# A change to a kernel

A Trainium2 kernel in raw Bass. Each change is traced through the code before it is run; then its result is given, and at the end why.

## The inputs

From the reference program:

~~~python
kernel_name = 'mk_cond_resid_d4_seqx_r4_2d7332'
~~~

The reference program's inputs, by name, type and shape:

~~~text
x: float32 [64, 64, 256]
cond_2048: float32 [64, 512]
L0_cond_q_weight: float32 [256, 256]
L0_cond_k_weight: float32 [256, 256]
L0_cond_v_weight: float32 [256, 256]
L0_cond_w_weight: float32 [256, 256]
L0_cond_u_weight: float32 [256, 256]
L1_cond_q_weight: float32 [256, 256]
L1_cond_k_weight: float32 [256, 256]
L1_cond_v_weight: float32 [256, 256]
L1_cond_w_weight: float32 [256, 256]
L1_cond_u_weight: float32 [256, 256]
L2_cond_W_in: float32 [1024, 256]
L2_cond_W_conv: float32 [512, 1, 4]
L2_cond_b_conv: float32 [512]
L2_cond_ln_g: float32 [512]
L2_cond_ln_b: float32 [512]
L2_cond_W_xproj: float32 [48, 512]
L2_cond_W_dt: float32 [16, 16]
L2_cond_b_dt: float32 [16]
L2_cond_A_log: float32 [16]
L2_cond_D: float32 [512]
L2_cond_W_out: float32 [256, 512]
L3_cond_W_in: float32 [1024, 256]
L3_cond_W_conv: float32 [512, 1, 4]
L3_cond_b_conv: float32 [512]
L3_cond_ln_g: float32 [512]
L3_cond_ln_b: float32 [512]
L3_cond_W_xproj: float32 [48, 512]
L3_cond_W_dt: float32 [16, 16]
L3_cond_b_dt: float32 [16]
L3_cond_A_log: float32 [16]
L3_cond_D: float32 [512]
L3_cond_W_out: float32 [256, 512]
~~~

## The kernel

This version passes the check below. Parts that the changes do not touch are left out, as marked.

~~~python
# ... lines 1 to 3 stand in the diff
from contextlib import ExitStack
B, S, H, DI, N = 64, 64, 256, 512, 16
HEADS = 16
HD = H // HEADS
P = 128
GB = P // N
G = B // GB
TOK = GB * S
HC, DC = H // P, DI // P
TT = TOK // P
LAYERS = 2
QW = 4
PASSES = G // QW
# ... lines 17 to 31 stand in the diff
def cond_resid_kernel(nc, xT, condT, attw, win, wconv, chan, wxp, wdt, dtv, wout, dskip,
                      ident_d, sel_d, masks_d, rowmask_d, out):
    f32, bf16 = mybir.dt.float32, mybir.dt.bfloat16
    ALU, ACT, AX = mybir.AluOpType, mybir.ActivationFunctionType, mybir.AxisListType
    ds = bass.ds
    def scratch(name, shape, dt):
        return nc.dram_tensor(name, shape, dt, kind="Internal").ap()
    xn_d = scratch("xn_d", (G, P, DC, TOK), f32)
    sg_d = scratch("sg_d", (G, P, DC, TOK), f32)
    xpart_d = scratch("xpart_d", (G, PARTS, GB, S * DI), bf16)
    bpart_d = scratch("bpart_d", (PARTS, (B * S + 1) * NB), bf16)
    kpart_d = scratch("kpart_d", (PARTS, G, S, GB, N), bf16)
# ... lines 44 to 50 stand in the diff
        def sem(name):
            return es.enter_context(nc.semaphore(name))
        def sb(name, shape, dt=f32, where=None):
            return (where or es).enter_context(nc.sbuf_tensor(name, shape, dt))
# ... lines 55 to 61 stand in the diff
        rowmask = sb("rowmask", [P, GB], bf16)
        ones_h = sb("ones_h", [P, P])
# ... lines 64 to 70 stand in the diff
        bmask = masks[:, 4:12]
# ... lines 72 to 74 left out
        dco = sb("dco", [P, LAYERS * 5, HC, B], where=att)
        qk_t = sb("qk_t", [P, LAYERS * HC, B], where=att)
# ... lines 77 to 82 stand in the diff
        xs = sb("xs", [P, HC, TOK], where=att)
# ... lines 84 to 104 left out
        ssm = ExitStack()
# ... lines 106 to 112 left out
        A01 = sb("A01", [N, 1], where=ssm)
        Wo = sb("Wo", [P, DC, H], where=ssm)
        Dsk = sb("Dsk", [P, DC, 1], where=ssm)
# ... lines 116 to 126 stand in the diff
        xp = sb("xp", [P, DC, GB, S + 3], where=front)
# ... lines 128 to 157 left out
        tvr = sb("tvr", [P, TT, 34], where=front)
# ... lines 159 to 169 stand in the diff
        scan.close()
        post = ExitStack()
        yt = sb("yt", [P, 2, TT, DI], where=post)
# ... lines 173 to 176 left out
        (ld, cst, csq_r) = [sem(n) for n in ("loaded", "constants", "condsq_ready")]
        (wsq_r, dco_mm, dco_e, dco_r, tab_r) = [sem(n) for n in
            ("att_wsq", "dcoef_mm", "dcoef_squares", "dcoef_ready", "tables_ready")]
        (xs_r, mean_r, xm_r, sq_r, var_r, rstd_r, xn_r) = [sem(n) for n in
            ("xs_ready", "mean_ready", "xm_ready", "sq_ready", "var_ready", "rstd_ready", "xn_ready")]
        (q_mm, k_mm, v_mm, q_r, k_r, v_r, vs_r) = [sem(n) for n in
            ("q_mm", "k_mm", "v_mm", "q_ready", "k_ready", "v_ready", "vscaled_ready")]
        (vt_mm, vbd_r, sc_mm, max_r, sub_r, exp_r, sum_r, rcp_r, pn_r, pe_r) = [sem(n) for n in
# ... lines 185 to 189 left out
        (sw_in, tA_r, A_r, xr_mm, g_mm, xp_r, sgt_r, sg_r, sg_st, acc_r, cv_r, th_r, z_r) = [sem(n) for n in
            ("ssm_weights", "tanhA", "A_ready", "xr_mm", "gate_mm", "xp_ready", "gate_tanh", "gate_ready",
             "gate_stored", "acc_ready", "conv_ready", "tanh_ready", "z_ready")]
        (zm_mm, zc_r, zq_r, zv_mm, zr_r, xg_r, xf_r, xf_st, x2_r, nrm_mm, xw_mm, rt_r) = [sem(n) for n in
            ("zmean_mm", "zc_ready", "zsq_ready", "zvar_mm", "zrstd_ready", "xgain_ready", "xnorm_ready",
             "xnorm_stored", "xnsq_ready", "norm_mm", "xproj_mm", "tok_recip")]
        (mn_r, dts_r, dt2_mm, dtt_r, am_r, C_r, Bd_r, pk_mm, n2_r, pick_s, pick_st) = [sem(n) for n in
            ("minnorm", "dt_copied", "dt2_mm", "dt_tanh", "decay_ready", "C_ready", "Bd_ready", "pick_mm",
             "n2_ready", "pick_ready", "pick_stored")]
        (tok_mm, tv_s, tv_st, xt_mm, xh_r, xr1_r, xmi_r, xlo_r, xq_st) = [sem(n) for n in
            ("tok_mm", "tok_step", "tok_stored", "xturn_mm", "xhi_ready", "xrest_ready", "xmid_ready",
             "xlo_ready", "xparts_stored")]
        dlg_r, dco_g, rg_r, zg_r, ng_r, mm_r = [sem(n) for n in
            ("dcoef_log", "dcoef_guess", "rstd_guess", "zrstd_guess", "norm_guess", "minnorm_ready")]
        zero_st = sem("zero_stored")
        w_in = [sem(f"att_weights{n}") for n in range(LAYERS)]
        w_use = sem("att_weights_in_use")
        so_in = sem("ssm_out_weights")
        cond_in = sem("cond_loaded")
        x_in = [sem("x_first"), sem("x_rest")]
        passed = sem("wait_passed")
        set_r = sem("scan_set")
# ... lines 212 to 235 stand in the diff
            return m[:, r, :, :].rearrange("p j (e k) -> p j e k", k=S)[:, :, 4:8, :]
        def diag_of(m, h):
            v = m[:, h, :, :].rearrange("p g (u r) -> p g u r", r=GB)
            return v[:, :, 0:CH * CH:CH + 1, :]
        @block.sync
        def _(sp):
# ... lines 242 to 246 left out
            sp.dma_start(X[:, 0, :, :], xT[:, 0]).then_inc(x_in[0], 16)
# ... lines 248 to 254 stand in the diff
            sp.wait_ge(zero_st, 16 * (PARTS + 1))
            sp.wait_ge(w_use, LAYERS)
            def load_front(n):
                for dst, src in ((Win, win), (Wc, wconv), (Ch, chan), (Wx, wxp)):
                    sp.dma_start(dst[:, :, :], src[ds(n, 1)].rearrange("a p c o -> p (a c) o")).then_inc(sw_in, 16)
                for dst, src in ((Wdt, wdt), (dtp, dtv)):
# ... lines 261 to 267 stand in the diff
                    sp.dma_start(dst[:, :, :], src[ds(l, 1)].rearrange("a p c o -> p (a c) o")).then_inc(so_in, 16)
                def store_gate(n, g):
                    sp.wait_ge(sg_r, n * DC + DC)
                    sp.dma_start(sg_d[ds(g, 1)].rearrange("a p c t -> p (a c) t"), sg[:, :, :]).then_inc(sg_st, 16)
                def store_x(it, g):
                    sp.wait_ge(xf_r, it * DC + DC)
                    sp.dma_start(xn_d[ds(g, 1)].rearrange("a p c t -> p (a c) t"), z[:, :, :]).then_inc(xf_st, 16)
                def store_scan(it, g, ps):
# ... lines 276 to 295 left out
                    for j, src in enumerate((xh, xmi, xlo)):
                        sp.dma_start(xpart_d[ds(g, 1), j].rearrange("a (k b) (t c) -> (a b t) k c", k=TT, c=DI),
                                     src[:, :, :]).then_inc(xq_st, 16)
                def stored(groups):
                    n = l * G + groups + 1
                    for landed, dmas in ((pick_st, 2), (tv_st, TV_STORES), (xq_st, 3)):
                        sp.wait_ge(landed, n * (16 * dmas))
                        alone(sp)
                def load_tables(ps):
# ... lines 305 to 336 stand in the diff
                store_gate(l * G, 0)
                with sp.Fori(0, QW) as g:
# ... lines 339 to 343 left out
                with sp.Fori(QW, G - 1) as g:
                    store_x(l * G + g, g)
                    store_gate(l * G + g + 1, g + 1)
# ... lines 347 to 396 stand in the diff
                        load_gate(g2 * 2 + u + 2, u)
                        load_y(g2 * 2 + u + 2, u)
            with sp.Fori(0, G) as g:
# ... lines 400 to 404 left out
        def _(pl):
            pl.memset(ones_h[:, :], 1.0 / H).then_inc(cst, 1)
            pl.memset(ones_d[:, :], 1.0 / DI).then_inc(cst, 1)
            pl.memset(ones_n[:, :], 1.0).then_inc(cst, 1)
# ... lines 409 to 418 stand in the diff
                    pl.wait_ge(v_r, it * 2 + 2)
                    pl.wait_ge(tab_r, l * 2 + 2)
                    pl.tensor_tensor(vsc[:, :, :].rearrange("p c (b t) -> p c b t", t=S), vTd[:, :, :, 0, :],
                                     vs_t[:, ds(l * HC, HC), ds(g * GB, GB)].unsqueeze(3).broadcast_to([P, HC, GB, S]),
                                     ALU.mult).then_inc(vs_r, 1)
                    for r in range(2):
                        pl.wait_ge(rcp_r, it * 2 + r + 1)
                        pl.tensor_tensor(late_half(pn, r), late_half(ex, r), rs[:, r, :].rearrange("p (j e) -> p j e", j=4)[:, :, 4:8]
                                         .unsqueeze(3).broadcast_to([P, 4, 4, S]), ALU.mult).then_inc(pn_r, 1)
                    pl.wait_ge(t2_r, it * 2 + 2)
# ... lines 429 to 438 stand in the diff
                def last_parts(it):
                    pl.wait_ge(xq_st, it * 48 + 48)
                    for k in range(TT):
                        pl.wait_ge(xmi_r, it * TT + k + 1)
                        pl.tensor_tensor(xlo[:, k, :], xr1[:, k, :], xmi[:, k, :], ALU.subtract).then_inc(xlo_r, 1)
                def stage(ps, c2, h):
# ... lines 445 to 516 stand in the diff
                act.activation(Wsq[:, l * 5:l * 5 + 5, :, :], Wl[:, l * 5:l * 5 + 5, :, :], ACT.Square).then_inc(wsq_r, 1)
# ... lines 518 to 520 left out
            act.activation(dco[:, :, :, :].rearrange("p w c b -> p (w c b)"), dlg[:, :, :].rearrange("p l f -> p (l f)"), ACT.Exp,
                           scale=-0.5).then_inc(dco_g, 1)
            act.wait_ge(ld, 16 * 4)
            with act.Fori(0, LAYERS) as l:
# ... lines 525 to 578 left out
                with act.Fori(0, G - 1) as g:
# ... lines 580 to 588 stand in the diff
            act.sem_inc(tv_st, TV_STORES * 16)
            act.sem_inc(xq_st, 48)
            with act.Fori(0, LAYERS) as l:
# ... lines 592 to 595 left out
                def tap(n):
                    for m in range(DC):
                        act.wait_ge(xp_r, n * DC + m + 1)
                        act.activation(acc[:, m, :].rearrange("p (b t) -> p b t", t=S), xp[:, m, :, 3:3 + S], ACT.Identity,
                                       scale=Wc[:, m, 3:4], bias=Ch[:, m, 0:1]).then_inc(acc_r, 1)
# ... lines 601 to 613 left out
                def body(it, ahead):
# ... lines 615 to 642 left out
                    act.wait_ge(xq_st, it * 48 + 48)
# ... lines 644 to 656 left out
                squares(l * G)
# ... lines 658 to 674 stand in the diff
                for m in range(HC):
                    if free:
                        free(m)
                    for c in range(HC):
# ... lines 679 to 685 stand in the diff
                for w in range(5):
# ... lines 687 to 696 left out
            with pe.Fori(0, LAYERS) as l:
# ... lines 698 to 797 left out
                with pe.Fori(0, G - 1) as g:
# ... lines 799 to 806 stand in the diff
                alone(pe)
# ... lines 808 to 821 left out
                def body(it, g, ahead):
# ... lines 823 to 862 left out
                    for i, (src, off) in enumerate(((Bd, 0), (am, 0), (Bd, 1), (am1, 0), (Cn, 0))):
                        for k in range(TT):
                            c0 = (i * TT + k) * N
# ... lines 866 to 874 left out
                pe.wait_ge(xr1_r, l * (G * TT) + G * TT + TT)
# ... lines 876 to 927 stand in the diff
                    alone(pe)
                    pe.wait_ge(po_in[u], (l * (G // 2) + n2) * 64 + 64)
# ... lines 930 to 952 left out
        def _(v):
# ... lines 954 to 1073 left out
            v.sem_inc(po_done, 1)
# ... lines 1075 to 1083 stand in the diff
                v.tensor_scalar(A01[:, :], tA[:, :], -0.01, None, ALU.mult).then_inc(A_r, 1)
# ... lines 1085 to 1090 left out
                def embed(n, g):
                    for m in range(DC):
                        v.wait_ge(xr_mm, n * DC + m + 1)
                        v.tensor_tensor(xp[:, m, :, 3:3 + S], tiled(PS[:, m, :]), by_batch(cond, m, g), ALU.add).then_inc(xp_r, 1)
# ... lines 1095 to 1119 left out
                def body(it, g, ahead):
# ... lines 1121 to 1170 left out
                    v.tensor_tensor(tvr[:, :, :], tv[:, :, :], tvp[:, 0, :, :], ALU.subtract).then_inc(tv_s, 1)
# ... lines 1172 to 1174 left out
                    v.tensor_tensor(tvp[:, 2, :, :], tvr[:, :, :], tvp[:, 1, :, :], ALU.subtract).then_inc(tv_s, 1)
# ... lines 1176 to 1180 left out
                with v.Fori(0, G - 1) as g:
                    body(l * G + g, g, True)
                body(l * G + G - 1, G - 1, False)
# ... lines 1184 to 1223 stand in the diff
                    v.wait_ge(po_in[u], (l * (G // 2) + n2) * 64 + 64)
                    for m in range(DC):
                        v.wait_ge(po_mm, it * DC + m + 1)
                        v.scalar_tensor_tensor(out=yf[:, m, :], in0=xnp[:, u, m, :], scalar=Dsk[:, m, :], in1=PS[:, m, :],
                                               op0=ALU.mult, op1=ALU.add).then_inc(yf_r, 1)
                        v.wait_ge(yf_r, it * DC + m + 1 + DC)
                        v.tensor_tensor(yg[:, u, m, :], yf[:, m, :], sgp[:, u, m, :], ALU.mult).then_inc(yg_r, 1)
# ... lines 1231 to 1245 left out
def kernel(**inputs):
# ... lines 1247 to 1268 left out
    p = np.arange(P)
    arrays["ident"] = np.eye(P, dtype=np.float32)
# ... lines 1271 to 1277 stand in the diff
    feed, args = {}, []
    for name in ("xT", "condT", "attw", "win", "wconv", "chan", "wxp", "wdt", "dtv", "wout", "dskip", "ident", "sel", "masks", "rowmask"):
        arr = np.ascontiguousarray(arrays[name])
# ... lines 1281 to 1286 left out
~~~

## The check

Each version is built for the chip and then run in the instruction-level simulator with its race detector on. The run must end, and the outputs must be finite and agree with the reference within bounds. A version can fail by a data race, a semaphore race, a deadlock, NaN or inf, wrong values, a read of memory that it has not written, or a refusal by the build. The simulator fills memory that was never written with NaN and refuses most reads of bytes that still belong to an earlier tile. The race detector takes semaphore waits and drains, with what follows from them, as order. Queue order serves between TensorE's matmuls and transposes, except in the row-tile case below; on another engine it does not order a compute instruction's write after an earlier compute instruction's read, whatever the distance. It also counts as data races, when nothing orders them, two engines on one PSUM bank and 32-partition quadrant, reads included; two matmuls from different row tiles of one tiling mode into one bank and quadrant; and two Pool instructions in which different Q7 cores both read or both write the same 16 partitions, the cores being counted from each operand's start partition. A wait on an engine's compute instruction covers its earlier compute instructions. Most reads of SBUF or PSUM bytes last written under another tensor's name are refused, padding included.

## Change 1, to the kernel above

~~~diff
--- before.py
+++ after.py
@@ -1,3 +1,4 @@
+import math
 import numpy as np
 import concourse.bass as bass
 from concourse import mybir
@@ -17,15 +18,19 @@
 CH = 4
 CHUNKS = S // CH
 PARTS = 3
-XROWS = PARTS * PARTS * GB
+SPREAD = 4
+XROWS = SPREAD * PARTS * GB
 CROW = XROWS
 KROWS = CROW + PARTS
+XB, XT = 4, 2
+HALVES = S // XT
+ONE_PAIR = 1.0 + 0x3F80 / 2 ** 23
 STRIP = (2 * CH - 1) * GB
 MID = (CH - 1) * GB
 NB = N + 1
 CLIP = 10.0
 EPS_IN, EPS_DM = 1e-5, 1e-8
-TABLES = PARTS * PARTS + 3
+TABLES = PARTS * PARTS + 2
 SSM_LOADS = 6
 LN_EXP_SET = 6
 LEAST = 1e-18
@@ -44,7 +49,7 @@
     kap_d = scratch("kap_d", (PASSES, PARTS, S + 1, QW, GB), bf16)
     cc_d = scratch("cc_d", (G, P, S + 1), f32)
     a_d = scratch("a_d", (G, P, S), f32)
-    y_d = scratch("y_d", (G, GB, S + 1, DI), f32)
+    y_d = scratch("y_d", (CHUNKS, G, CH * GB, DI), f32)
     es = ExitStack()
     with es:
         es.enter_context(nc.allow_non_contiguous_dma(reason="a few short columns for each group"))
@@ -55,7 +60,6 @@
         PS = es.enter_context(nc.psum_tensor("PS", [P, 8, 512], f32))
         X = sb("X", [P, G, HC, TOK])
         cond = sb("cond", [P, DC, B])
-        condsq = sb("condsq", [P, DC, B])
         ident = sb("ident", [P, P])
         sel = sb("sel", [N, GB, P])
         masks = sb("masks", [P, 12])
@@ -64,7 +68,6 @@
         ones_d = sb("ones_d", [P, P])
         ones_n = sb("ones_n", [P, N])
         zero_b = sb("zero_b", [P, QW * GB], bf16)
-        one_b = sb("one_b", [P, DI], bf16)
         eps = sb("eps", [P, 3])
         par = [masks[:, 0:1], masks[:, 1:2]]
         half = masks[:, 2:4]
@@ -77,6 +80,7 @@
         vs_t = sb("vs_t", [P, LAYERS * HC, B], where=att)
         dsq = sb("dsq", [P, LAYERS, 5 * HC * B], where=att)
         setup = ExitStack()
+        condsq = sb("condsq", [P, DC, B], where=setup)
         Wsq = sb("Wsq", [P, LAYERS * 5, HC, H], where=setup)
         dlg = sb("dlg", [P, LAYERS, 5 * HC * B], where=setup)
         setup.close()
@@ -116,11 +120,9 @@
         Uw = sb("Uw", [P, 2, QW, CH, GB, N], bf16, where=ssm)
         By = sb("By", [P, 2, CH, QW, STRIP], bf16, where=ssm)
         Wy = sb("Wy", [P, 2, QW, CH * CH * GB], where=ssm)
-        W64 = sb("W64", [P, QW, 32], where=ssm)
         Ast = sb("Ast", [P, 2, QW, CH], where=ssm)
-        Bk = sb("Bk", [P, PASSES, QW, 32], bf16, where=ssm)
         def tables(n, where):
-            return (sb(f"Ub{n}", [P, QW, S, NB], bf16, where=where), sb(f"Cc{n}", [P, QW, S + 1], where=where),
+            return (sb(f"Ub{n}", [P, QW, S + 1, NB], bf16, where=where), sb(f"Cc{n}", [P, QW, S + 1], where=where),
                     sb(f"At{n}", [P, QW, S], where=where))
         pass_tables = [tables(0, ssm)]
         front = ExitStack()
@@ -159,11 +161,10 @@
         tvp = sb("tvp", [P, PARTS, TT, 34], bf16, where=front)
         front.close()
         scan = ExitStack()
-        xq = sb("xq", [P, 2, QW, CH, DI], bf16, where=scan)
+        xq = sb("xq", [P, XB, QW, XT, DI], bf16, where=scan)
         q = sb("q", [P, 2, QW, DI], where=scan)
         R = sb("R", [P, QW, DI], where=scan)
         ys = sb("ys", [P, 2, DI], where=scan)
-        ye = sb("ye", [P, DI], where=scan)
         pass_tables.append(tables(1, scan))
         xnp = sb("xnp", [P, 2, DC, TOK], where=scan)
         sgp = sb("sgp", [P, 2, DC, TOK], where=scan)
@@ -212,24 +213,26 @@
         pad_r = sem("pads_set")
         one_r = sem("ones_rows_set")
         tab_in = [sem(f"scan_tables{n}") for n in range(PASSES)]
-        xq_in = [sem("xq_in0"), sem("xq_in1")]
-        pl_st, pe_w, dv_q, ac_r, pe_yq, dv_y = [sem(n) for n in
-            ("staged", "w_ready", "q_ready2", "R_ready", "q_used", "y_ready")]
+        xq_in = [sem(f"xq_in{n}") for n in range(XB)]
+        const_in = [sem("const_rows0"), sem("const_rows1")]
+        pl_u, pl_a, pl_y, pe_w, dv_q, ac_r, pe_yq, dv_y, ep_q = [sem(n) for n in
+            ("inputs_staged", "decay_staged", "outputs_staged", "w_ready", "q_ready2", "R_ready", "q_used", "y_ready", "end_q")]
         y_out = [sem("y_out0"), sem("y_out1")]
-        ep_w, ep_q, ep_y, ep_r, ep_out, r_init = [sem(n) for n in
-            ("end_staged", "end_q", "end_y_mm", "end_y", "end_out", "R_start")]
+        tab_zero = sem("table_zeroed")
         po_in = [sem("post_in0"), sem("post_in1")]
         po_mm, yf_r, yg_r, o_mm, po_done = [sem(n) for n in
             ("yturn_mm", "y_sum", "y_gated", "out_mm", "post_done")]
         fin = sem("final")
         turn_bank = (4, 6, 4, 6, 4, 0, 4, 0)
-        STAGED = QW + 3
-        Y_STORES = PASSES * CHUNKS // 2 * QW * 16
+        USED, READY, KEPT, W0 = 16, 20, 2, 32
+        Y_STORES = PASSES * (CHUNKS // 2) * 16
         TV_STORES = 6 * PARTS
-        XQ = PARTS + 2
+        XQ = PARTS * 16
         block = es.enter_context(nc.Block())
         def alone(eng):
             eng.sem_inc(passed, 1)
+        def words(t):
+            return t.reshape([P, math.prod(t.shape[1:])]).bitcast(f32)[:, :]
         def early_half(m, r):
             return m[:, r, :, :].rearrange("p j (e k) -> p j e k", k=S)[:, :, 0:4, :]
         def late_half(m, r):
@@ -248,7 +251,7 @@
             sp.dma_start(X[:, 1:G, :, :], xT[:, 1:G]).then_inc(x_in[1], 16)
             sp.dma_start(sel[:, :, :], sel_d).then_inc(ld, 16)
             sp.dma_start(rowmask[:, :], rowmask_d).then_inc(ld, 16)
-            sp.wait_ge(cst, 8)
+            sp.wait_ge(cst, 7)
             for i in range(PARTS):
                 sp.dma_start(bpart_d[i, N:NB].rearrange("(a o) -> a o", o=1), zero_b[0:1, 0:1]).then_inc(zero_st, 16)
             sp.dma_start(kap_d[:, :, 0].rearrange("s i g b -> (s i) (g b)"), zero_b[0:PASSES * PARTS, :]).then_inc(zero_st, 16)
@@ -261,7 +264,7 @@
                     sp.dma_start(dst[:, :], src[ds(n, 1)].rearrange("a p o -> (a p) o")).then_inc(sw_in, 16)
             load_front(0)
             sp.wait_ge(x_done, LAYERS * G + 1)
-            sp.wait_ge(set_r, 4)
+            sp.wait_ge(set_r, 3)
             with sp.Fori(0, LAYERS) as l:
                 sp.wait_ge(po_done, l * G + 1)
                 for dst, src in ((Wo, wout), (Dsk, dskip)):
@@ -305,32 +308,30 @@
                     Ub, Cc, At = pass_tables[ps]
                     for i in range(PARTS):
                         for j in range(PARTS):
-                            r0 = (i * PARTS + j) * GB
-                            sp.dma_start(Ub[r0:r0 + GB, :, :, :].rearrange("b g t n -> b g (t n)"),
+                            r0 = SPREAD * j * GB + i
+                            sp.dma_start(Ub[r0:r0 + SPREAD * (GB - 1) + 1:SPREAD, :, 0:S, :].rearrange("b g t n -> b g (t n)"),
                                          bpart_d[i, ps * (QW * TOK * NB):(ps + 1) * (QW * TOK * NB)]
                                          .rearrange("(g b f) -> b g f", g=QW, b=GB)).then_inc(tab_in[ps], 16)
                     sp.dma_start(Cc[:, :, :], cc_d[ps * QW:ps * QW + QW].rearrange("g p s -> p g s")).then_inc(tab_in[ps], 16)
                     sp.dma_start(At[:, :, :], a_d[ps * QW:ps * QW + QW].rearrange("g p s -> p g s")).then_inc(tab_in[ps], 16)
-                    sp.dma_start(Bk[CROW:CROW + PARTS, ps, :, 0:GB], kap_d[ps, :, S]).then_inc(tab_in[ps], 16)
-                def load(h, ps, ck_of):
+                def load_x(ps, k):
                     for i in range(PARTS):
-                        r0 = i * (PARTS * GB)
-                        sp.dma_start(xq[r0:r0 + PARTS * GB, h, :, :, :].rearrange("p g t c -> p g (t c)"),
-                                     xpart_d[ps * QW:ps * QW + QW, :, :, ds(ck_of * (CH * DI), CH * DI)]
-                                     .rearrange("g j b f -> (j b) g f")).then_inc(xq_in[h], 16)
-                    sp.dma_start(Uw[CROW:CROW + PARTS, h, :, :, :, :].rearrange("p g t b n -> p g (t b n)"),
-                                 kpart_d[:, ps * QW:ps * QW + QW, ds(ck_of * CH, CH)].rearrange("i g t b n -> i g (t b n)")).then_inc(xq_in[h], 16)
+                        sp.dma_start(xq[i:XROWS:SPREAD, k % XB, :, :, :].rearrange("p g t c -> p g (t c)"),
+                                     xpart_d[ps * QW:ps * QW + QW, :, :, k * (XT * DI):(k + 1) * (XT * DI)]
+                                     .rearrange("g j b f -> (j b) g f")).then_inc(xq_in[k % XB], 16)
+                def load_constants(ps, ck):
+                    h = ck % 2
+                    sp.dma_start(Uw[CROW:KROWS, h, :, :, :, :].rearrange("p g t b n -> p g (t b n)"),
+                                 kpart_d[:, ps * QW:ps * QW + QW, ck * CH:ck * CH + CH].rearrange("i g t b n -> i g (t b n)")).then_inc(const_in[h], 16)
                     sp.dma_start(By[CROW:KROWS, h, :, :, MID:MID + GB].rearrange("p t g b -> p (t g) b"),
-                                 kap_d[ps, :, ds(ck_of * CH, CH)].rearrange("i t g b -> i (t g) b")).then_inc(xq_in[h], 16)
-                def store(h, ps, cn, ck_of):
-                    sp.wait_ge(dv_y, cn + 3)
-                    for w in range(QW):
-                        sp.dma_start(y_d[ps * QW + w, :, ds(ck_of * CH, CH), :].rearrange("b t c -> t b c"),
-                                     ys[32 * w:32 * w + 32, h, :]).then_inc(y_out[h], 16)
+                                 kap_d[ps, :, ck * CH + 1:ck * CH + CH + 1].rearrange("i t g b -> i (t g) b")).then_inc(const_in[h], 16)
+                def store_y(ps, ck):
+                    sp.wait_ge(dv_y, (l * PASSES + ps) * CHUNKS + ck + 1 + KEPT)
+                    sp.dma_start(y_d[ck, ps * QW:ps * QW + QW].rearrange("g r c -> (g r) c"), ys[:, ck % 2, :]).then_inc(y_out[ck % 2], 16)
                 def load_y(g, u):
                     for b2 in range(2):
                         sp.dma_start(yt[b2 * S:(b2 + 1) * S, u, :, :],
-                                     y_d[ds(g, 1), :, 1:S + 1, :].rearrange("a (k b) t c -> b (a t) k c", b=2)[b2]).then_inc(po_in[u], 16)
+                                     y_d[:, ds(g, 1)].rearrange("k a (t j b) c -> b k t (a j) c", t=CH, b=2)[b2]).then_inc(po_in[u], 16)
                 def load_gate(g, u):
                     sp.dma_start(xnp[:, u, :, :], xn_d[ds(g, 1)].rearrange("a p c t -> p (a c) t")).then_inc(po_in[u], 16)
                     sp.dma_start(sgp[:, u, :, :], sg_d[ds(g, 1)].rearrange("a p c t -> p (a c) t")).then_inc(po_in[u], 16)
@@ -347,50 +348,59 @@
                     store_scan(l * G + g, g, 1)
                 store_x(l * G + G - 1, G - 1)
                 sp.wait_ge(one_r, l + 1)
-                load(0, 0, 0)
-                load(1, 0, 1)
+                for k in range(XB):
+                    load_x(0, k)
+                for ck in range(2):
+                    load_constants(0, ck)
                 store_scan(l * G + G - 1, G - 1, 1)
                 stored(G)
+                sp.wait_ge(tab_zero, l + 2)
                 load_tables(1)
                 for ps in range(PASSES):
-                    c0 = (l * PASSES + ps) * CHUNKS
-                    if ps == PASSES - 1:
-                        sp.wait_ge(sg_st, l * (16 * G) + 16 * G + 16)
-                        sp.wait_ge(xf_st, l * (16 * G) + 16 * G + 16)
-                        alone(sp)
-                        for u in range(2):
-                            load_gate(u, u)
-                        load_front(l * -1 + 1)
-                    with sp.Fori(0, CHUNKS // 2 - 1) as c2:
-                        for h in range(2):
-                            cn = c0 + c2 * 2 + h
-                            sp.wait_ge(pe_yq, cn * (2 * CH) + 2 * CH + 16)
-                            load(h, ps, c2 * 2 + h + 2)
-                            store(h, ps, cn, c2 * 2 + h)
-                    for h in range(2):
-                        cn = c0 + CHUNKS - 2 + h
-                        if ps + 1 < PASSES:
-                            sp.wait_ge(pe_yq, cn * (2 * CH) + 2 * CH + 16)
-                            load(h, ps + 1, h)
-                        elif h == 0:
-                            sp.wait_ge(pe_yq, cn * (2 * CH) + 2 * CH + 16)
-                            for n in range(2):
-                                sp.wait_ge(y_out[n], l * Y_STORES + Y_STORES)
+                    pi = l * PASSES + ps
+                    def y_done(n):
+                        sp.wait_ge(pe_yq, pi * (2 * S) + 2 * n + USED)
+                    for c2 in range(CHUNKS // 2):
+                        for s8 in range(4):
+                            n = 8 * c2 + 2 * s8 + 1
+                            if c2 + 1 < CHUNKS // 2 or ps + 1 < PASSES or s8 < 2:
+                                y_done(n)
+                            if c2 + 1 < CHUNKS // 2:
+                                load_x(ps, 4 * c2 + s8 + XB)
+                            elif ps + 1 < PASSES:
+                                load_x(ps + 1, s8)
+                            elif s8 == 0:
                                 alone(sp)
-                            sp.wait_ge(ep_out, l * (PASSES * QW * 16) + (PASSES - 1) * (QW * 16) + 16)
+                                for h in range(2):
+                                    sp.wait_ge(y_out[h], l * Y_STORES + Y_STORES // PASSES + 16)
+                                    alone(sp)
+                                load_y(0, 0)
+                            elif s8 == 1:
+                                load_y(1, 1)
+                            if s8 == 0 and (c2 or ps):
+                                store_y(ps - (c2 == 0), (2 * c2 - 1) % CHUNKS)
+                            if s8 == 2:
+                                store_y(ps, 2 * c2)
+                            if s8 % 2:
+                                ck = 2 * c2 + s8 // 2
+                                if ck + 2 < CHUNKS:
+                                    y_done(4 * ck + 4)
+                                    load_constants(ps, ck + 2)
+                                elif ps + 1 < PASSES:
+                                    y_done(4 * ck + 4)
+                                    load_constants(ps + 1, ck + 2 - CHUNKS)
+                        if ps + 1 == PASSES and c2 == 0:
+                            sp.wait_ge(sg_st, l * (16 * G) + 16 * G + 16)
+                            sp.wait_ge(xf_st, l * (16 * G) + 16 * G + 16)
                             alone(sp)
-                            for u in range(2):
-                                load_y(u, u)
-                        store(h, ps, cn, CHUNKS - 2 + h)
-                    sp.wait_ge(ep_r, l * PASSES + ps + 2)
+                        if ps + 1 == PASSES and c2 in (1, 2):
+                            load_gate(c2 - 1, c2 - 1)
+                        if ps + 1 == PASSES and c2 == 3:
+                            load_front(l * -1 + 1)
+                store_y(PASSES - 1, CHUNKS - 1)
+                for h in range(2):
+                    sp.wait_ge(y_out[h], l * Y_STORES + Y_STORES + 16)
                     alone(sp)
-                    for w in range(QW):
-                        sp.dma_start(y_d[ps * QW + w, :, S, :], ye[32 * w:32 * w + GB, :]).then_inc(ep_out, 16)
-                for n in range(2):
-                    sp.wait_ge(y_out[n], l * Y_STORES + Y_STORES + QW * 16)
-                    alone(sp)
-                sp.wait_ge(ep_out, l * (PASSES * QW * 16) + PASSES * QW * 16 + 16)
-                alone(sp)
                 with sp.Fori(0, G // 2 - 1) as g2:
                     for u in range(2):
                         sp.wait_ge(yg_r, (l * G + g2 * 2 + u) * DC + DC)
@@ -409,10 +419,7 @@
             for n, value in enumerate((EPS_IN, 4 * EPS_IN, EPS_DM)):
                 pl.memset(eps[:, n:n + 1], value).then_inc(cst, 1)
             pl.memset(zero_b[:, :], 0.0).then_inc(cst, 1)
-            pl.memset(one_b[:, :], 1.0).then_inc(cst, 1)
-            pl.sem_inc(pl_st, 1)
-            pl.sem_inc(ep_w, 1)
-            pl.wait_ge(cst, 8)
+            pl.wait_ge(cst, 7)
             with pl.Fori(0, LAYERS) as l:
                 with pl.Fori(0, G) as g:
                     it = l * G + g
@@ -429,10 +436,12 @@
                     pl.tensor_tensor(t3[:, :, :], X[:, ds(g, 1), :, :].rearrange("p a c t -> p (a c) t"), t2[:, :, :],
                                      ALU.add).then_inc(t3_r, 1)
             pl.wait_ge(x_done, LAYERS * G + 1)
-            for buf, value in ((By[:, :, :, :, :], 0.0), (Wy[:, :, :, :], 0.0), (Bk[:, :, :, :], 0.0), (W64[:, :, :], 0.0)):
-                pl.memset(buf, value).then_inc(set_r, 1)
-            pl.wait_ge(set_r, 4)
+            for buf in (words(By), Wy[:, :, :, :],
+                        words(pass_tables[0][0])):
+                pl.memset(buf, 0.0).then_inc(set_r, 1)
+            pl.wait_ge(set_r, 3)
             alone(pl)
+            pl.sem_inc(tab_zero, 1)
             with pl.Fori(0, LAYERS) as l:
                 pl.wait_ge(po_done, l * G + 1)
                 alone(pl)
@@ -445,72 +454,57 @@
                     Ub, Cc, At = pass_tables[ps]
                     cn = (l * PASSES + ps) * CHUNKS + c2 * 2 + h
                     s0 = c2 * (2 * CH) + h * CH
-                    pl.wait_ge(pe_yq, cn * (2 * CH) + 2 * CH)
-                    pl.wait_ge(dv_y, cn + 1)
-                    pl.wait_ge(ac_r, cn * (4 * CH) + 4)
+                    pl.wait_ge(pe_w, cn * (QW * CH) - 2 * QW * CH + QW * CH + W0)
                     alone(pl)
                     for w in range(QW):
                         pl.tensor_tensor(Uw[0:XROWS, h, w, :, :, :],
                                          Ub[0:XROWS, w, ds(s0, CH), 0:N].unsqueeze(2).broadcast_to([XROWS, CH, GB, N]),
                                          rowmask[0:XROWS, :].unsqueeze(1).unsqueeze(3).broadcast_to([XROWS, CH, GB, N]),
-                                         ALU.mult).then_inc(pl_st, 1)
+                                         ALU.mult).then_inc(pl_u, 1)
+                    pl.wait_ge(ac_r, cn * (QW * CH) - 2 * QW * CH + QW * CH + READY)
+                    alone(pl)
+                    pl.tensor_copy(Ast[:, h, :, :], At[:, :, ds(s0, CH)]).then_inc(pl_a, 1)
+                    pl.wait_ge(pe_yq, cn * (2 * CH) - 2 * (2 * CH) + 2 * CH + USED)
+                    alone(pl)
                     pl.tensor_tensor(By[0:XROWS, h, :, :, MID:MID + GB],
-                                     Ub[0:XROWS, :, ds(s0, CH), N:NB].rearrange("p g t o -> p t g o").broadcast_to([XROWS, CH, QW, GB]),
+                                     Ub[0:XROWS, :, ds(s0 + 1, CH), N:NB].rearrange("p g t o -> p t g o").broadcast_to([XROWS, CH, QW, GB]),
                                      rowmask[0:XROWS, :].unsqueeze(1).unsqueeze(1).broadcast_to([XROWS, CH, QW, GB]),
-                                     ALU.mult).then_inc(pl_st, 1)
-                    pl.tensor_tensor(diag_of(Wy, h), Cc[:, :, ds(s0, CH)].unsqueeze(3).broadcast_to([P, QW, CH, GB]),
+                                     ALU.mult).then_inc(pl_y, 1)
+                    pl.tensor_tensor(diag_of(Wy, h), Cc[:, :, ds(s0 + 1, CH)].unsqueeze(3).broadcast_to([P, QW, CH, GB]),
                                      bmask.unsqueeze(1).unsqueeze(1).broadcast_to([P, QW, CH, GB]),
-                                     ALU.mult).then_inc(pl_st, 1)
-                    pl.tensor_copy(Ast[:, h, :, :], At[:, :, ds(s0, CH)]).then_inc(pl_st, 1)
+                                     ALU.mult).then_inc(pl_y, 1)
                 with pl.Fori(0, G - 1) as g:
                     last_parts(l * G + g)
                 pl.wait_ge(xlo_r, l * (G * TT) + (G - 1) * TT)
                 pl.wait_ge(zc_r, l * (G * DC) + G * DC)
                 alone(pl)
-                pl.memset(xq[64:96, :, :, :, :], 1.0).then_inc(one_r, 1)
-                pl.wait_ge(one_r, l + 1)
-                alone(pl)
+                pl.memset(words(xq), ONE_PAIR).then_inc(one_r, 1)
                 pl.wait_ge(tab_in[0], l * (16 * TABLES) + 16 * TABLES)
                 alone(pl)
                 for h in range(2):
                     stage(0, 0, h)
                 last_parts(l * G + G - 1)
                 pl.wait_ge(xlo_r, l * (G * TT) + G * TT)
+                pl.wait_ge(xq_st, l * (G * 48) + G * 48 + 48)
                 pl.wait_ge(sg_st, l * (16 * G) + 16 * G + 16)
                 pl.wait_ge(xf_st, l * (16 * G) + 16 * G + 16)
                 alone(pl)
-                pl.memset(R[:, :, :], CLIP).then_inc(r_init, 1)
-                pl.wait_ge(r_init, l * PASSES + 1)
+                pl.memset(words(pass_tables[1][0]), 0.0).then_inc(tab_zero, 1)
+                with pl.Fori(1, CHUNKS // 2) as c2:
+                    for h in range(2):
+                        stage(0, c2, h)
+                pl.wait_ge(tab_in[1], l * (16 * TABLES) + 16 * TABLES)
                 alone(pl)
-                for ps in range(PASSES):
-                    pi = l * PASSES + ps
-                    with pl.Fori(1, CHUNKS // 2) as c2:
-                        for h in range(2):
-                            stage(ps, c2, h)
-                    pl.wait_ge(ep_y, pi + 1)
-                    pl.wait_ge(ep_r, pi + 1)
-                    alone(pl)
-                    Cc = pass_tables[ps][1]
-                    pl.tensor_tensor(W64[:, :, 0:GB], Cc[:, :, S:S + 1].broadcast_to([P, QW, GB]),
-                                     bmask.unsqueeze(1).broadcast_to([P, QW, GB]), ALU.mult).then_inc(ep_w, 1)
-                    if ps + 1 < PASSES:
-                        pl.wait_ge(tab_in[ps + 1], l * (16 * TABLES) + 16 * TABLES)
-                        pl.wait_ge(ep_w, pi + 2)
-                        alone(pl)
-                        stage(ps + 1, 0, 0)
-                        pl.wait_ge(ep_q, pi + 1)
-                        alone(pl)
-                        pl.memset(R[:, :, :], CLIP).then_inc(r_init, 1)
-                        pl.wait_ge(r_init, pi + 2)
-                        alone(pl)
-                        stage(ps + 1, 0, 1)
+                with pl.Fori(0, CHUNKS // 2) as c2:
+                    for h in range(2):
+                        stage(1, c2, h)
         @block.scalar
         def _(act):
             def logarithm_set():
                 act.add_instruction(mybir.InstLoadActFuncSet(name=nc.get_next_instruction_name(), act_func_set_id=LN_EXP_SET))
             logarithm_set()
             act.wait_ge(cond_in, 16)
-            act.wait_ge(cst, 8)
+            act.wait_ge(cst, 7)
             act.activation(condsq[:, :, :], cond[:, :, :], ACT.Square).then_inc(csq_r, 1)
             for l in range(LAYERS):
                 act.wait_ge(w_in[l], 16)
@@ -580,9 +574,8 @@
                     body(l * G + g, True)
                 body(l * G + G - 1, False)
             act.wait_ge(x_done, LAYERS * G + 1)
-            act.sem_inc(y_out[0], 64)
-            act.sem_inc(y_out[1], 64)
-            act.sem_inc(ep_out, 16)
+            act.sem_inc(y_out[0], 16)
+            act.sem_inc(y_out[1], 16)
             act.sem_inc(sg_st, 16)
             act.sem_inc(xf_st, 16)
             act.sem_inc(pick_st, 32)
@@ -658,17 +651,22 @@
                 with act.Fori(0, G - 1) as g:
                     body(l * G + g, True)
                 body(l * G + G - 1, False)
+                def clamp(pi, c2, first):
+                    for h in range(2):
+                        cn = pi * CHUNKS + c2 * 2 + h
+                        act.wait_ge(pl_a, cn + 1)
+                        if first and h == 0:
+                            act.wait_ge(pe_yq, pi * (2 * S) + USED)
+                        for t in range(CH):
+                            for w in range(QW):
+                                act.wait_ge(dv_q, cn * (QW * CH) + QW * t + w + 1 + QW)
+                                act.activation(R[:, w, :], q[:, t % 2, w, :], ACT.Relu,
+                                               scale=Ast[:, h, w, t:t + 1]).then_inc(ac_r, 1)
                 with act.Fori(0, PASSES) as ps:
                     pi = l * PASSES + ps
-                    with act.Fori(0, CHUNKS // 2) as c2:
-                        for h in range(2):
-                            cn = pi * CHUNKS + c2 * 2 + h
-                            act.wait_ge(pl_st, cn * STAGED + STAGED + 1)
-                            for t in range(CH):
-                                for w in range(QW):
-                                    act.wait_ge(dv_q, cn * (QW * CH) + QW * t + w + 1 + QW)
-                                    act.activation(R[:, w, :], q[:, t % 2, w, :], ACT.Relu,
-                                                   scale=Ast[:, h, w, t:t + 1]).then_inc(ac_r, 1)
+                    clamp(pi, 0, True)
+                    with act.Fori(1, CHUNKS // 2) as c2:
+                        clamp(pi, c2, False)
         @block.tensor
         def _(pe):
             def project(bank, w, rhs, done, free=None):
@@ -679,7 +677,7 @@
                         mm = pe.matmul(PS[:, bank + m, :], W[:, w, c, m * P:(m + 1) * P], rhs[:, c, :],
                                        start=(c == 0), stop=(c == HC - 1))
                     mm.then_inc(done, 1)
-            pe.wait_ge(cst, 8)
+            pe.wait_ge(cst, 7)
             pe.wait_ge(csq_r, 1)
             for l in range(LAYERS):
                 pe.wait_ge(wsq_r, l + 1)
@@ -799,8 +797,8 @@
                     body(l * G + g, True)
                 body(l * G + G - 1, False)
             pe.wait_ge(x_done, LAYERS * G + 1)
-            pe.sem_inc(pe_yq, 16)
-            pe.sem_inc(ep_y, 1)
+            pe.sem_inc(pe_yq, USED)
+            pe.sem_inc(pe_w, W0)
             with pe.Fori(0, LAYERS) as l:
                 pe.wait_ge(sw_in, l * (16 * SSM_LOADS) + 16 * SSM_LOADS)
                 pe.wait_ge(po_done, l * G + 1)
@@ -876,52 +874,57 @@
                 pe.wait_ge(pick_s, l * (2 * G) + 2 * G)
                 pe.wait_ge(tv_s, l * (11 * G) + 11 * G)
                 alone(pe)
-                with pe.Fori(0, PASSES) as ps:
+                def inputs(pi, c2, s8):
+                    n = c2 * 8 + s8
+                    cn = pi * CHUNKS + c2 * 2 + s8 // CH
+                    h, t = s8 // CH % 2, s8 % CH
+                    hb = s8 // XT % XB
+                    if s8 % XT == 0:
+                        pe.wait_ge(xq_in[hb], (pi * (HALVES // XB) + c2 + s8 // 8) * XQ + XQ)
+                    if t == 0:
+                        pe.wait_ge(const_in[h], (pi * (CHUNKS // 2) + c2 + s8 // 8) * 32 + 32)
+                        pe.wait_ge(pl_u, cn * QW + QW)
+                    for w in range(QW):
+                        pe.wait_ge(dv_q, pi * (QW * S) + n * QW + w + 1)
+                        pe.matmul(PS[:, w, :], Uw[0:KROWS, h, w, t, :, :].rearrange("p b n -> p (b n)"),
+                                  xq[0:KROWS, hb, w, s8 % XT, :], start=True, stop=True).then_inc(pe_w, 1)
+                def y_of(pi, c2, s8, last=False, spare=None):
+                    n = c2 * 8 + s8
+                    h, t = (s8 - 1) // CH, (s8 - 1) % CH
+                    cn = pi * CHUNKS + c2 * 2 + h
+                    hb, xt = spare if last else (s8 // XT % XB, s8 % XT)
+                    if t == 0:
+                        pe.wait_ge(dv_y, cn - 2 + 1 + KEPT)
+                        pe.wait_ge(pl_y, cn * 2 + 2)
+                    for p in range(2):
+                        if last:
+                            pe.wait_ge(ep_q, pi * 2 + p + 1)
+                        else:
+                            pe.wait_ge(dv_q, pi * (QW * S) + n * QW + 2 * p + 2 + QW)
+                        for w in (2 * p, 2 * p + 1):
+                            pe.matmul(PS[32 * w:32 * w + 32, 4 + h, :], Wy[:, h, w, t * 32:(t + 1) * 32],
+                                      R[:, w, :] if last else q[:, s8 % 2, w, :], start=(t == 0), stop=False, skip_group_check=True)
+                        for w in (2 * p, 2 * p + 1):
+                            mm = pe.matmul(PS[32 * w:32 * w + 32, 4 + h, :], By[0:KROWS, h, t, w, MID - t * GB:MID + (CH - t) * GB],
+                                           xq[0:KROWS, hb, w, xt, :], start=False, stop=(t == CH - 1), skip_group_check=True)
+                        mm.then_inc(pe_yq, 1)
+                inputs(l * PASSES, 0, 0)
+                inputs(l * PASSES, 0, 1)
+                for ps in range(PASSES):
                     pi = l * PASSES + ps
-                    def inputs(cn, c2, h, t):
-                        if t == 0:
-                            pe.wait_ge(xq_in[h], (pi * (CHUNKS // 2) + c2) * (XQ * 16) + XQ * 16)
-                            pe.wait_ge(pl_st, cn * STAGED + STAGED + 1)
-                        for w in range(QW):
-                            pe.wait_ge(dv_q, cn * (QW * CH) + QW * t + w + 1)
-                            pe.matmul(PS[:, w, :], Uw[0:KROWS, h, w, t, :, :].rearrange("p b n -> p (b n)"),
-                                      xq[0:KROWS, h, w, t, :], start=True, stop=True).then_inc(pe_w, 1)
-                    def y_of(cn, h, t):
-                        if t == 0:
-                            pe.wait_ge(dv_y, cn + 1)
-                        for p in range(2):
-                            pe.wait_ge(dv_q, cn * (QW * CH) + QW * t + 2 * p + 2 + QW)
-                            for w in (2 * p, 2 * p + 1):
-                                pe.matmul(PS[32 * w:32 * w + 32, 4 + h, :], Wy[:, h, w, t * 32:(t + 1) * 32],
-                                          q[:, t % 2, w, :], start=(t == 0), stop=False, skip_group_check=True)
-                            for w in (2 * p, 2 * p + 1):
-                                mm = pe.matmul(PS[32 * w:32 * w + 32, 4 + h, :], By[0:KROWS, h, t, w, MID - t * GB:MID + (CH - t) * GB],
-                                               xq[0:KROWS, h, w, t, :], start=False, stop=(t == CH - 1), skip_group_check=True)
-                            mm.then_inc(pe_yq, 1)
-                    def chunk(c2, h, ahead):
-                        cn = pi * CHUNKS + c2 * 2 + h
-                        for t in range(1, CH):
-                            inputs(cn, c2, h, t)
-                            y_of(cn, h, t - 1)
-                        if ahead:
-                            inputs(cn + 1, c2 + h, 1 - h, 0)
-                        y_of(cn, h, CH - 1)
-                    inputs(pi * CHUNKS, 0, 0, 0)
                     with pe.Fori(0, CHUNKS // 2 - 1) as c2:
-                        for h in range(2):
-                            chunk(c2, h, True)
-                    chunk(CHUNKS // 2 - 1, 0, True)
-                    chunk(CHUNKS // 2 - 1, 1, False)
-                    pe.wait_ge(ep_q, pi + 1)
-                    pe.wait_ge(ep_w, pi + 2)
-                    for w in range(QW):
-                        mm = pe.matmul(PS[32 * w:32 * w + 32, 6, :], W64[:, w, :], q[:, 1, w, :],
-                                       start=True, stop=False, skip_group_check=True)
-                    mm = pe.matmul(PS[:, 6, :], Bk[0:KROWS, ds(ps, 1), :, :].rearrange("p a g c -> p (a g c)"), one_b[0:KROWS, :],
-                                   start=False, stop=True, skip_group_check=True)
-                    mm.then_inc(ep_y, 1)
-                pe.wait_ge(ep_r, l * PASSES + PASSES + 1)
-                pe.wait_ge(dv_y, l * (PASSES * CHUNKS) + PASSES * CHUNKS + 2)
+                        for s8 in range(1, 9):
+                            inputs(pi, c2, s8 + 1)
+                            y_of(pi, c2, s8)
+                    for s8 in range(1, 8):
+                        if s8 < 7:
+                            inputs(pi, CHUNKS // 2 - 1, s8 + 1)
+                        y_of(pi, CHUNKS // 2 - 1, s8)
+                    if ps + 1 < PASSES:
+                        inputs(pi + 1, 0, 0)
+                        inputs(pi + 1, 0, 1)
+                    y_of(pi, CHUNKS // 2 - 1, 8, last=True, spare=(0, 0) if ps + 1 < PASSES else (XB - 1, XT - 1))
+                pe.wait_ge(dv_y, l * (PASSES * CHUNKS) + PASSES * CHUNKS + KEPT)
                 alone(pe)
                 def turn_y(it, n2, u):
                     pe.wait_ge(so_in, l * 32 + 32)
@@ -1075,9 +1078,8 @@
             v.sem_inc(xr1_r, TT)
             v.sem_inc(yf_r, DC)
             v.sem_inc(dv_q, QW)
-            v.sem_inc(ac_r, 20)
-            v.sem_inc(dv_y, 2)
-            v.sem_inc(ep_r, 1)
+            v.sem_inc(ac_r, READY)
+            v.sem_inc(dv_y, KEPT)
             with v.Fori(0, LAYERS) as l:
                 v.wait_ge(po_done, l * G + 1)
                 v.wait_ge(tA_r, l + 1)
@@ -1184,40 +1186,42 @@
                 v.wait_ge(xf_st, l * (16 * G) + 16 * G + 16)
                 v.wait_ge(sg_st, l * (16 * G) + 16 * G + 16)
                 alone(v)
-                with v.Fori(0, PASSES) as ps:
+                def step(pi, c2, s8, first):
+                    n = c2 * 8 + s8
+                    for w in range(QW):
+                        v.wait_ge(pe_w, pi * (QW * S) + n * QW + w + 1 + W0)
+                        if first and s8 == 0:
+                            if w == 0:
+                                v.wait_ge(pe_yq, pi * (2 * S) - 4 + USED)
+                            v.tensor_scalar(q[:, 0, w, :], PS[:, w, :], -1.0, CLIP, ALU.mult, ALU.add).then_inc(dv_q, 1)
+                            continue
+                        v.wait_ge(ac_r, pi * (QW * S) + n * QW - QW + w + 1 + READY)
+                        if w % 2 == 0 and first and s8 < 3:
+                            v.wait_ge(pe_yq, pi * (2 * S) - 2 + USED)
+                        elif w % 2 == 0:
+                            v.wait_ge(pe_yq, pi * (2 * S) + n * 2 - 6 + w // 2 + 1 + USED)
+                        v.scalar_tensor_tensor(out=q[:, s8 % 2, w, :], in0=R[:, w, :], scalar=2 * CLIP, in1=PS[:, w, :],
+                                               op0=ALU.min, op1=ALU.subtract).then_inc(dv_q, 1)
+                def keep_y(pi, ck, h):
+                    v.wait_ge(pe_yq, pi * (2 * S) + ck * (2 * CH) + 2 * CH + USED)
+                    v.wait_ge(y_out[h], pi * (CHUNKS // 2 * 16) + (ck - h) * 8 + 16)
+                    v.tensor_copy(ys[:, h, :], PS[:, 4 + h, :]).then_inc(dv_y, 1)
+                def eight(pi, c2, first, before):
+                    for s8 in range(8):
+                        step(pi, c2, s8, first)
+                        if s8 == 2 and before:
+                            keep_y(pi, c2 * 2 - 1, 1)
+                        if s8 == 6:
+                            keep_y(pi, c2 * 2, 0)
+                for ps in range(PASSES):
                     pi = l * PASSES + ps
-                    v.wait_ge(r_init, pi + 1)
-                    alone(v)
-                    def step(cn, t):
-                        for w in range(QW):
-                            n = QW * t + w
-                            v.wait_ge(pe_w, cn * (QW * CH) + n + 1)
-                            v.wait_ge(ac_r, cn * (QW * CH) + n + 17)
-                            if w % 2 == 0:
-                                v.wait_ge(pe_yq, cn * (2 * CH) + 2 * t + w // 2 + 13)
-                            v.scalar_tensor_tensor(out=q[:, t % 2, w, :], in0=R[:, w, :], scalar=2 * CLIP, in1=PS[:, w, :],
-                                                   op0=ALU.min, op1=ALU.subtract).then_inc(dv_q, 1)
-                    def chunk(c2, h, ahead):
-                        cn = pi * CHUNKS + c2 * 2 + h
-                        for t in range(1, CH):
-                            step(cn, t)
-                        if ahead:
-                            step(cn + 1, 0)
-                        v.wait_ge(pe_yq, cn * (2 * CH) + 2 * CH + 16)
-                        v.wait_ge(y_out[h], (pi * (CHUNKS // 2) + c2) * 64 + 64)
-                        v.tensor_copy(ys[:, h, :], PS[:, 4 + h, :]).then_inc(dv_y, 1)
-                    step(pi * CHUNKS, 0)
-                    with v.Fori(0, CHUNKS // 2 - 1) as c2:
-                        for h in range(2):
-                            chunk(c2, h, True)
-                    chunk(CHUNKS // 2 - 1, 0, True)
-                    chunk(CHUNKS // 2 - 1, 1, False)
-                    v.wait_ge(ac_r, pi * (4 * S) + 4 * S + 20)
-                    v.wait_ge(pe_yq, pi * (CHUNKS * 2 * CH) + CHUNKS * 2 * CH + 16)
-                    v.tensor_scalar(q[:, 1, :, :], R[:, :, :], 2 * CLIP, None, ALU.min).then_inc(ep_q, 1)
-                    v.wait_ge(ep_y, pi + 2)
-                    v.wait_ge(ep_out, pi * 64 + 16)
-                    v.tensor_copy(ye[:, :], PS[:, 6, :]).then_inc(ep_r, 1)
+                    eight(pi, 0, True, ps > 0)
+                    with v.Fori(1, CHUNKS // 2) as c2:
+                        eight(pi, c2, False, True)
+                    for p in range(2):
+                        v.wait_ge(ac_r, pi * (QW * S) + QW * S - QW + 2 * p + 2 + READY)
+                        v.tensor_scalar(R[:, 2 * p:2 * p + 2, :], R[:, 2 * p:2 * p + 2, :], 2 * CLIP, None, ALU.min).then_inc(ep_q, 1)
+                keep_y(l * PASSES + PASSES - 1, CHUNKS - 1, 1)
                 def gated(it, n2, u):
                     v.wait_ge(so_in, l * 32 + 32)
                     alone(v)
@@ -1271,7 +1275,7 @@
     arrays["sel"] = (p == np.arange(GB)[:, None] * N + np.arange(N)[:, None, None]).astype(np.float32)
     arrays["masks"] = np.concatenate([(p[:, None] // HD % 2 == np.arange(2)), (p[:, None] // S == np.arange(2)),
                                       (p[:, None] // N == np.arange(GB))], axis=1).astype(np.float32)
-    rowmask = ((p[:, None] % GB == np.arange(GB)) & (p[:, None] < XROWS)).astype(np.float32)
+    rowmask = ((p[:, None] // SPREAD % GB == np.arange(GB)) & (p[:, None] % SPREAD < PARTS) & (p[:, None] < XROWS)).astype(np.float32)
     nc = bacc.Bacc("TRN2", target_bir_lowering=False, num_devices=1)
     bf = mybir.dt.np(mybir.dt.bfloat16)
     arrays["rowmask"] = rowmask.astype(bf)
~~~

### Trace

1. Hunks in order.
- Constants: XROWS = 4·3·8 = 96, CROW = 96, KROWS = 99, XB = 4, XT = 2, TABLES = 11.
- y_d becomes (CHUNKS, G, 32, DI).
- condsq moves to setup; one_b, W64, Bk and ye go; Ub gains a column; xq has four slots.
- Semaphores: pl_st splits into pl_u, pl_a, pl_y; const_in and tab_zero appear; ep_w, ep_y, ep_r, ep_out, r_init go.
- SP: new table, x, constant and y transfers.
- Pool: word memsets, stage with three waits.
- ACT: clamp. PE: inputs and y_of. DVE: step, keep_y, eight. Host: rowmask.

2. Row map. Ub part i of batch b for x-part j goes to row 32j + i + 4b. The last slice runs from 66 to stop 95, inside 96. xq[i:96:4] takes 24 rows in (j b) order, so its row is 4(8j+b)+i. The host mask uses p // 4 % 8 = b and p % 4 < 3. The three agree. Rows 3 mod 4 hold ones in xq and zeros in Ub.

3. Are those rows written? `pl.memset(words(xq), ONE_PAIR)`: 1.0 + 0x3F80/2^23 has bits 0x3F803F80, two bf16 ones. xq, By (1792 elements) and Ub (4·65·17 = 4420) are all whole words. Ub0 is cleared before set_r reaches 3, and SP waits for that. Ub1 is cleared in every layer, and SP waits `tab_zero, l + 2`: 2 at l = 0 (one sem_inc, one memset), 3 at l = 1. Constant rows 96 to 98 read ones set before one_r.

4. Meaning of the shift. Output n-1 uses q of step n plus beta, C and kappa at index n. stage takes `s0 + 1`, so chunk 15 takes 61 to 64. Ub column 64 is memset zero and untouched by the DMA, which fills 0:S. Cc has 65 columns, and kap_d index 64 exists. The final output is C·min(R, 2·CLIP) plus kappa, which is what the old W64 and Bk gave. The first step's `-PS + CLIP` equals the old start R = CLIP.

5. PE waits on slots. At c2 = 0, s8 = 8: hb = 0, and xq_in asks (pi·8+1)·48+48, the second load of slot 0. const_in asks the second 32, and pl_u asks (cn+1)·4 with cn = 2. At s8 = 9, t = 1 needs no new constant. The last trip issues inputs up to 7 and outputs up to 7, then the final output. Counts match.

6. DVE step. Does n = 3 overwrite q[1] too early? It asks pe_yq of 6-6+w//2+1+16, which is output n = 1 of the same pair. n = 10 asks 15+16, which is output n = 8. In the next pass step 0 asks -4, so output 62 is done; steps 1 and 2 ask -2. q[0] of step 0 has only ACT as reader, covered by ac_r. Each PS bank w is rewritten only after dv_q of the preceding step.

7. Pass boundary, as a possible cycle. PE inputs(pi+1,0,1) needs DVE step 0. That follows the two R minimums, which need ac_r of step 63. The final y_of needs ep_q. ACT writes R again only at `pe_yq ≥ pi·128 + 16`, after that y_of. DVE step 1 needs ACT, and nothing before y_of needs step 1. SP has loaded pass 1's slots 0 to 3 at y_done(57) to y_done(63), and chunk 0's constants at y_done(60). No cycle.

8. keep_y. Chunk 2c2 is copied after step 8c2+6 on output count 8ck+8, and PE starts bank 4+h again only on dv_y of chunk cn-2. For ps = 1, ck = -1: y_out asks pi·128, that is 16 plus seven stores, right for ys[1]. SP's store_y at s8 = 0 needs DVE step 8c2+2, whose slot 1 was loaded in the preceding trip. Bank 4 or 5 is never read and written together.

9. Pool's reuse of buffers. pe_w asks (cn-1)·16+32, which covers chunk cn-2 in Uw. ac_r asks (cn-1)·16+20, the same for Ast, and pe_yq asks (cn-1)·8+16, the same for By and Wy. SP's constants for ck+2 follow y_done(4ck+4), the last reader.

10. yt over xq. If post and scan share a base, yt[0] and yt[1] are slots 0 and 1 at 8 KiB each. load_y follows y_done(57) and y_done(59), and the final y_of uses spare (3, 1). Pass 0's stores are covered by y_out ≥ l·256+144. The two loads touch groups 0 and 1 only.

11. load_y shape. The source is k16, t4, j4, c512 against 64 partitions × 4 × 512. Row t·8+j·2+b matches the store, and partition 4k+t is the token. Source t and j fuse (4·1024 = 8·512), though the destination splits between them, so a common split has four dimensions. The old ys store also had unequal shapes ([4,8,512] against [32,512]), but with three. The Trainium skill does not say whether the builder limits this. It stays open as a build risk.

12. Removed r_init. It ordered DVE's first q write and the R writes behind Pool's last last_parts. Now DVE reaches step 0 through pl_u of stage(0,0,0), which Pool issues before `last_parts(l * G + G - 1)`. Can q or R lie over xr1, xmi or xlo? The old R memset and q writes had no wait for the last xq_st, while that DMA reads xh, xmi and xlo, so those do not lie there. xr1 is read by Pool, and its allocation is left out, so that overlap cannot be settled. The xq memset precedes the last last_parts, so xq is clear of all of them.

13. The Ub1 memset has xlo_r, full xq_st, sg_st and xf_st, but no pick_st or tv_st, which `stored(G)` gave the old table DMA. Whether tvp lies there depends on left-out allocations. Space falls: from the start of scan, xnp starts about 2048 - 136 = 1912 bytes lower. The post tiles are partly hidden, though yt, yf and yg come to about 40 KiB against an xnp offset near 71 KiB.

14. Weighing. Every printed count, slot and index closes. What remains is a possible race over hidden front tiles (q or R against xr1, Ub1 against the tv tiles) and the four-dimension y load. The riskiest new access is the final y_of reading R, closed by `pe.wait_ge(ep_q, ...)` and ACT's `pe_yq` wait. The forecast is a pass, with a data race as the first alternative.

Verdict before the run: it passes the check (chance of passing: 64 in 100).

### Result

The version passed the check. It also gave the right result on a Trainium2 chip.

## Why change 1 passed

A near version failed with a data race:

~~~text
RaceCondition: Single-core race (core 0)
READ(xq) without proper synchronization with prior op WRITE(xq) that updates xq_in3 to 400, but this READ only waited on xq_in3 >= 384. The prior op is SDMA packets on HWDGE queue of SP (qSPDynamicHW) engines 0,1,2,3,4,5,6,7,8,9,10,11 (#397 on engine 0).
Prior Instruction I-878 :  SP DMACopy wait:S[q_used]>=R[SP_tmp_875] out=[dt.bfloat16@xq_set+12288:[[65536, 24], [1024, 4], [1, 1024]]] in=[dt.bfloat16@xpart_d_set+3148800:[[32768, 24], [786432, 4], [1, 1024]]] queue=qSPDynamicHW mode=Copy oob_is_err=True cce_op=AluOpType.bypass single_packet=False ant_dge_precooked=False  update:S[xq_in3]+=16
[cut]
~~~

From that version to this one:

~~~diff
--- before.py
+++ after.py
@@ -25,5 +25,5 @@
 XB, XT = 4, 2
 HALVES = S // XT
-ONE_PAIR = 1.0019569396972656
+ONE_PAIR = 1.0 + 0x3F80 / 2 ** 23
 STRIP = (2 * CH - 1) * GB
 MID = (CH - 1) * GB
@@ -889,9 +889,9 @@
                         pe.matmul(PS[:, w, :], Uw[0:KROWS, h, w, t, :, :].rearrange("p b n -> p (b n)"),
                                   xq[0:KROWS, hb, w, s8 % XT, :], start=True, stop=True).then_inc(pe_w, 1)
-                def y_of(pi, c2, s8, last=False):
+                def y_of(pi, c2, s8, last=False, spare=None):
                     n = c2 * 8 + s8
                     h, t = (s8 - 1) // CH, (s8 - 1) % CH
                     cn = pi * CHUNKS + c2 * 2 + h
-                    hb, xt = ((s8 - 1) // XT % XB, XT - 1) if last else (s8 // XT % XB, s8 % XT)
+                    hb, xt = spare if last else (s8 // XT % XB, s8 % XT)
                     if t == 0:
                         pe.wait_ge(dv_y, cn - 2 + 1 + KEPT)
@@ -924,5 +924,5 @@
                         inputs(pi + 1, 0, 0)
                         inputs(pi + 1, 0, 1)
-                    y_of(pi, CHUNKS // 2 - 1, 8, last=True)
+                    y_of(pi, CHUNKS // 2 - 1, 8, last=True, spare=(0, 0) if ps + 1 < PASSES else (XB - 1, XT - 1))
                 pe.wait_ge(dv_y, l * (PASSES * CHUNKS) + PASSES * CHUNKS + KEPT)
                 alone(pe)
~~~

The tightest place is the closing `y_of(..., last=True)` between the passes. It adds output 63 of pass 0 and signals `pe_yq` counts 127 and 128. SP refills slot 3 for pass 1 after `y_done(63)`, which asks only for 126 + USED, so a closing read of slot 3 can meet that DMA.

The near version computed `(s8 - 1) // XT % XB`, which is 3. Its message shows this pair: the write at `xq_set+12288` (slot 3, 3·4·2·512) takes source 3148800 = 4·786432 + 3·1024, which is pass 1, k = 3. It raises `xq_in3` to 400, while the PE read had waited for 384, pass 0's eighth load. The diff also changes `ONE_PAIR`: the near value has bits 0x3F804020, the bf16 pair 2.5 and 1.0 in place of two ones. That changes values only and has no part in the reported race.

`spare=(0, 0) if ps + 1 < PASSES` keeps it right. `inputs(pi + 1, 0, 0)` has already waited for slot 0's new load. The slot's next refill waits `y_done(1)`, output 0 of the next pass, two counts beyond 128. Which finite data is read does not matter: Ub column 64 is zero, so only the kappa rows against ones count. In the last pass slot 3 gets no refill, while slots 0 and 1 are where `load_y` may land.

The rule, that semaphore waits or drains, with what follows from them, must order the DMA write and the read, comes from the check.

The trace in hindsight. The forecast was right, but the deciding place was only half tested. Step 7 lists the refills at `y_done(57)` to `y_done(63)` and the closing `y_of`, yet asks only about a cycle. Step 10 checks spare (3, 1) for the last pass; spare (0, 0) is never examined. Step 14 names the R read as riskiest, while the near version broke on the xq read of the same call. The slot, bank and semaphore counts of steps 5, 6, 8 and 9 recount correctly. The pass settles step 11's doubt about the y load's shape. It also shows no race in the hidden overlaps of steps 12 and 13, which rested on left-out allocations.

To carry over. When a loop's last use is moved past the refill of a rotating buffer, compare the count the refill waits for with the count that last use signals, separately for the boundary between passes and for the final pass.
